# A change to a kernel

A Trainium2 kernel in raw Bass. Each change is traced through the code before it is run; then its result is given, and at the end why.

## The inputs

From the reference program:

~~~python
kernel_name = 'mk_conv_seq_d4_conv_nchw256_r2_39f99b'
~~~

The reference program's inputs, by name, type and shape:

~~~text
x: float32 [32, 128, 32, 32]
L0_conv_weight: float32 [4, 4, 32]
L0_conv_bias: float32 [4, 32]
L1_conv_ln_w: float32 [128]
L1_conv_ln_b: float32 [128]
L1_conv_W_in: float32 [512, 128]
L1_conv_conv_w: float32 [256, 4]
L1_conv_conv_b: float32 [256]
L1_conv_W_x: float32 [40, 256]
L1_conv_W_dt: float32 [256, 8]
L1_conv_b_dt: float32 [256]
L1_conv_A_log: float32 [256, 16]
L1_conv_Dp: float32 [256]
L1_conv_W_out: float32 [128, 256]
L2_conv_Wq: float32 [128, 128]
L2_conv_bq: float32 [128]
L2_conv_Wk: float32 [128, 128]
L2_conv_bk: float32 [128]
L2_conv_Wv: float32 [128, 128]
L2_conv_bv: float32 [128]
L2_conv_gamma: float32 [1]
L3_conv_theta_w: float32 [64, 128]
L3_conv_phi_w: float32 [64, 128]
L3_conv_conv_w: float32 [128, 128]
L3_conv_gamma: float32 [128]
L3_conv_beta: float32 [128]
~~~

## The kernel

This version passes the check below. Parts that the changes do not touch are left out, as marked.

~~~python
from contextlib import ExitStack
import concourse.bass as bass
from concourse import mybir
NB, C, HH, WW = 32, 128, 32, 32
L = HH * WW
F = C // 4
DI = 2 * C
NH = DI // C
NS = 16
KC = 4
DR = C // 16
# ... lines 12 to 21 stand in the diff
GL = GT * 128
EPS0, EPS_LN, EPS_BN = 1e-5, 1e-5, 1e-5
def build(nc, x, w0, b0, ln_w, ln_b, w_in, conv_w, conv_b, w_x, w_dt, b_dt, a_log, dp, w_out,
# ... lines 25 to 29 left out
    ctx = ExitStack()
# ... lines 31 to 52 stand in the diff
        w_k_t = sb("w_k_t", [128, C])
        w_v_t = sb("w_v_t", [128, C])
# ... lines 55 to 58 left out
        dp_diag = sb("dp_diag", [128, NH, 128])
        cvec = sb("cvec", [128, 32])
        neg_a = sb("neg_a", [128, NH, NS])
# ... lines 62 to 65 left out
        c_wb = cvec[:, 26:30]
        sums = sb("sums", [128, NB])
        gram = sb("gram", [128, 128])
# ... lines 69 to 80 left out
        xc = sb("xc", [128, NH, L])
# ... lines 82 to 100 stand in the diff
        ka = sb("ka", [128, L])
# ... lines 102 to 110 left out
        bst = sb("bst", [128, NB, NG // 2, 6])
# ... lines 112 to 125 stand in the diff
            return flat(t).rearrange("p (j n) -> p j n", j=TB)
        S = {}
        def s(name):
            if name not in S:
                S[name] = sem(name)
            return S[name]
# ... lines 132 to 139 stand in the diff
            s(f"fl{k}")
            s(f"out{k}")
# ... lines 142 to 152 stand in the diff
            scaled=NG // 2, out_ok=NG, bn_ok=NG // 2,
# ... lines 154 to 156 left out
        def wait(eng, name, b, k):
            value = b * PER[name] + k
            if isinstance(value, int) and value <= 0:
                return
            eng.wait_ge(S[name], value)
        def at(eng, name, value):
            if isinstance(value, int) and value <= 0:
# ... lines 164 to 172 stand in the diff
            (c_gam, gam.to_broadcast([128, 1])), (c_bng, bn_g), (c_bnb, bn_b), (c_cb, conv_b), (c_bdt, b_dt), (c_dp, dp),
# ... lines 174 to 177 left out
        TILE_AT = [6, 7, 11, 12, 13, 14, 15, 16]
        TILE_STEP = {16 * m + TILE_AT[t]: (m, t) for m in range(2) for t in range(TILES)}
        LATE = 4
        AT_C, AT_X, AT_Z, AT_P = 2, 5, 9, 11
        AT_R, AT_Q, AT_V = 3, 4, 6
        def cols(c):
            return slice(c * CH, (c + 1) * CH)
        mark = {}
        with nc.Block() as block:
            @block.gpsimd
            def _(pool):
                n = [0]
                def link(ins):
                    n[0] += 1
                    ins.then_inc(S["consts_made"], 1)
                    pool.wait_ge(S["consts_made"], n[0])
# ... lines 194 to 196 left out
                link(pool.memset(mask32[:, :], 0.0))
# ... lines 198 to 204 stand in the diff
                mark["consts"] = n[0]
                def front(fb, fc, r):
                    h = {AT_P + 3: 0, AT_P + 4: 1}.get(r)
                    if h is not None:
# ... lines 209 to 211 left out
                        pool.tensor_tensor(delta[:, h, cols(fc)], delta[:, h, cols(fc)], sp_l[:, h, :], ALU.add
                                           ).then_inc(S["delta_ok"], 1)
                        wait(pool, "delta_ok", fb, i)
                        wait(pool, "xc_ok", fb, i)
                        wait(pool, "x1_mm", fb - 1, fc + 1)
# ... lines 217 to 240 stand in the diff
                            if c == 0 and scan:
# ... lines 242 to 254 left out
            def _(dve):
# ... lines 256 to 258 left out
                dve.tensor_scalar(c_nshift, c_mean, -1.0 / L, None, ALU.mult).then_inc(S["mean0"], 1)
                n = [0]
                def link(ins, name="stats_chain"):
                    n[0] += 1
# ... lines 263 to 269 stand in the diff
                for h in range(NH):
# ... lines 271 to 273 left out
                def stat(m):
                    for q in range(2):
                        at(dve, "st_turned", 2 * m + q + 1)
                        at(dve, "st_gram", 2 * m + q - 1)
                        dve.tensor_copy(turned[q], psT[:, q, :]).then_inc(S["st_copied"], 1)
                stat(0)
                with dve.Fori(1, NB) as m:
# ... lines 281 to 287 stand in the diff
                link(dve.reduce_sum(dcov[:, 4:5], sums[:, :], AX))
# ... lines 289 to 291 left out
                dve.wait_ge(S["pe_setup"], 2)
# ... lines 293 to 337 left out
                dve.wait_ge(S["pe_setup"], 3)
                link(dve.tensor_copy(wcol[:, :], psT[:, 1, 0:4]))
                for i in range(4):
# ... lines 341 to 349 stand in the diff
                link(dve.tensor_copy(c_cc, psT[:, 1, 0:1]))
                mark["m0_done"] = n[0]
                def front(fb, fc, r):
                    for h, t in {AT_X + 1: [(0, 1), (0, 2)], AT_X + 3: [(0, 3), (1, 1)],
                                 AT_X + 4: [(1, 2), (1, 3)]}.get(r, []):
                        wait(dve, "tap0", fb, NH * fc + h + 1)
                        wait(dve, "conv", fb, (KC - 1) * (NH * fc + h) + t - 1)
# ... lines 357 to 406 stand in the diff
                        m, t = TILE_STEP[o - 1]
                        i = TILES * m + t
                        sl = i % 2
                        rs = i % (2 * GT)
                        wait(dve, "p_ok", a, i + 1)
                        wait(dve, "av_mm", a, i // GT - 1)
                        dve.reciprocal(rinv[:, rs:rs + 1], rsum[:, sl:sl + 1]).then_inc(S["rinv_ok"], 1)
# ... lines 414 to 448 left out
                def image(b, scan, more, att, late):
                    for c in range(NCH):
                        for r in range(NS):
                            k = NS * c + r
# ... lines 453 to 461 stand in the diff
                                rows(*front_of)
# ... lines 463 to 475 stand in the diff
                                front(*front_of, r)
# ... lines 477 to 504 left out
                        dve.tensor_tensor(fbuf[k], fbuf[k], xbuf[k], ALU.add).then_inc(S["fsum"], 1)
# ... lines 506 to 509 left out
            def _(act):
# ... lines 511 to 530 left out
                def front(fb, fc, r):
# ... lines 532 to 536 left out
                    if r == AT_C + 2:
# ... lines 538 to 540 left out
                        act.activation(rstd[:, :], lnv[:, :], ACT.Exp, scale=-0.5).then_inc(S["rs_ok"], 1)
                    if r == AT_X:
                        for h in range(NH):
                            wait(act, "xi_mm", fb, 2 * fc + h + 1)
                            lo = KC - 1 + fc * CH
                            act.activation(xi[:, h, lo:lo + CH], psT[:, h, :], ACT.Identity, bias=c_wb[:, h:h + 1]
# ... lines 547 to 553 stand in the diff
                    if r == AT_Z:
                        for h in range(NH):
                            wait(act, "conv", fb, (KC - 1) * (NH * fc + h + 1))
                            act.activation(xc[:, h, cols(fc)], xc[:, h, cols(fc)], ACT.Silu).then_inc(S["xc_ok"], 1)
                        for h in range(NH):
                            wait(act, "z_mm", fb, 2 * fc + h + 1)
                            act.activation(sz[:, h, cols(fc)], psT[:, h, :], ACT.Silu, bias=c_wb[:, NH + h:NH + h + 1]
# ... lines 561 to 568 stand in the diff
                        act.activation(sp_e[:, h, :], psT[:, h, :], ACT.Abs, bias=c_bdt[:, h:h + 1]
# ... lines 570 to 572 left out
                    if r in (AT_P + 2, AT_P + 3):
                        h = r - AT_P - 2
                        wait(act, "sp_abs", fb, 2 * fc + h + 1)
# ... lines 576 to 596 stand in the diff
                        i = TILES * m + t
                        for q in range(2):
                            wait(act, "turn", a, 2 * i + q + 1)
                            if t % GT == 0:
                                wait(act, "av_mm", a, i // GT - 1)
# ... lines 602 to 627 left out
                def spread(a, o):
                    if o - 3 in TILE_STEP and TILE_STEP[o - 3][1] % GT == GT - 1:
                        m, t = TILE_STEP[o - 3]
                        i = NG // 2 * m + t // GT
# ... lines 632 to 638 stand in the diff
                            k = NS * c + r
                            now = [(b - 1, k)] if att else []
                            if late and k < LATE:
                                now.append((b - 2, 2 * NS + k))
# ... lines 643 to 650 stand in the diff
                                if r == 1:
# ... lines 652 to 657 stand in the diff
                                spread(a, o)
                            if att and k == AT_R:
                                residual(b - 1, 1)
                            if scan and k == NS + AT_R:
# ... lines 662 to 669 stand in the diff
                            for a, o in now:
                                numer(a, o)
                            if front_of and r == AT_P:
                                front(*front_of, r)
# ... lines 674 to 680 stand in the diff
                with act.Fori(2, NB - 1) as b:
# ... lines 682 to 704 left out
            def _(pe):
                def mm(dst, lhsT, rhs, start=True, stop=True):
                    return pe.matmul(dst, lhsT, rhs, start=start, stop=stop)
                def wide(dst, lhsT, rhs, rows=128):
                    for c in range(NCH):
                        last = mm(dst[0:rows, c, :], lhsT, rhs[:, c * CH:(c + 1) * CH])
                    return last
# ... lines 712 to 718 stand in the diff
                    at(pe, "st_copied", 2 * (m - 1) + q + 1)
                    for j in range(4):
                        last = pe.transpose(psT[:, q, 128 * j:128 * j + 128],
                                            centred[k][:, (4 * q + j) * 128:(4 * q + j + 1) * 128], ident[:, :])
                    last.then_inc(S["st_turned"], 1)
                def st_gram(m, q, start=False, stop=False):
# ... lines 725 to 731 stand in the diff
                        st_turn(m + 1, 1 - k, q)
# ... lines 733 to 744 left out
                last.then_inc(S["pe_setup"], 1)
                pe.wait_ge(S["stats_chain"], mark["mixed"])
                for k in range(4):
# ... lines 748 to 755 stand in the diff
                pe.wait_ge(S["stats_chain"], mark["m0_done"])
                def front(what, fb, fc, att):
# ... lines 758 to 763 left out
                    if what == "gates":
# ... lines 765 to 768 left out
                        for h in range(NH):
                            mm(psT[:, h, :], w_in_t[:, DI + C * h:DI + C * h + C], xn[:, :]).then_inc(S["z_mm"], 1)
                    if what == "steps":
# ... lines 772 to 778 stand in the diff
                        if att:
                            wait(pe, "p_ok", *att["tile7"])
                        mm(psE[:, 0, :], avg[:, :], sq[:, :]).then_inc(S["var_mm"], 1)
                    if what == "inner":
# ... lines 783 to 785 left out
                        for h in range(NH):
                            mm(psT[:, h, :], w_in_t[:, C * h:C * h + C], xn[:, :]).then_inc(S["xi_mm"], 1)
                    if what == "rows":
                        wait(pe, "xc_ok", fb, 2 * fc + 2)
# ... lines 790 to 823 stand in the diff
                    mm(psE[:, 1, :], m0[:, :], xres[:, cols(ch)], stop=False)
                    for h in range(NH):
                        last = mm(psE[:, 1, :], w_out_t[:, h, :], g[:, h, cols(ch)], start=False, stop=(h == NH - 1))
                    last.then_inc(S["x1_mm"], 1)
                def energy(a, m, t, front, scan):
                    i = TILES * m + t
                    queries = (qa, x2)[m]
                    if t == 0:
# ... lines 832 to 835 left out
# ... lines 836 to 842 stand in the diff
                        last = mm(psE[:, c, :], queries[:, 128 * t:128 * t + 128], ka[:, cols(c)])
                    last.then_inc(S["e_mm"], 1)
# ... lines 845 to 871 left out
                def project(a, m, c, front, other):
# ... lines 873 to 883 left out
                    if m == 0:
# ... lines 885 to 889 left out
                        if c == NCH - 1:
                            last.then_inc(S["q_mm"], 1)
                def project_values(a, m, front):
# ... lines 893 to 896 left out
                    for j in range(TB):
# ... lines 898 to 919 stand in the diff
                    for c in range(NCH):
# ... lines 921 to 931 left out
                        for r in range(NS):
# ... lines 933 to 937 left out
                            def work(names):
                                for what in names.split():
                                    if what in FRONT:
                                        if front_of:
# ... lines 942 to 950 stand in the diff
                                    elif what == "residual":
                                        if att and c == 0:
                                            residual(b - 1, 1, front_of, (b - 2, 16) if late else None)
                                        if scan and c == 1:
                                            residual(b, 0, front_of, (b - 1, 8) if att else None)
                                    elif what in ("project0", "project1"):
                                        if att:
                                            project(b - 1, c, int(what == "project1"), front_of, late if c == 0 else scan)
                                    elif what == "project_values":
                                        if att:
                                            project_values(b - 1, c, front_of)
                                    for a, o in now:
                                        if what == "energy" and o in TILE_STEP:
                                            energy(a, *TILE_STEP[o], front_of, scan)
# ... lines 965 to 984 stand in the diff
# ... lines 985 to 989 left out
            def _(sp):
# ... lines 991 to 1002 left out
                def load_x(b):
                    sp.dma_start(xin[:, :], x[bass.ds(b, 1), :, :].rearrange("a c l -> c (a l)")).then_inc(S["x_in"], 16)
# ... lines 1005 to 1011 stand in the diff
                                     ).then_inc(S["f_out"], 16)
                    if att and scan:
                        wait(sp, "x1_mm", b - 1, 2)
                        load_residual(b, 1)
# ... lines 1016 to 1021 stand in the diff
                            load_residual(b + 1, 0)
                    if att:
# ... lines 1024 to 1029 stand in the diff
                    for k in range(SLOTS):
                        at(sp, f"out{k}", 16 * i)
                        sp.dma_start(fbuf[k], images(f_dram, i, k)).then_inc(S[f"fl{k}"], 16)
                        sp.dma_start(xbuf[k], images(x2_dram, i, k)).then_inc(S[f"fl{k}"], 16)
# ... lines 1034 to 1039 stand in the diff
                    image(b, True, True, True, True)
                image(NB - 1, True, False, True, True)
                wait(sp, "x1_mm", NB, 0)
# ... lines 1043 to 1068 left out
        w_in=np.asarray(L1_conv_W_in).T, conv_w=halves(L1_conv_conv_w), conv_b=halves(L1_conv_conv_b)[:, :, 0],
        w_x=halves(np.asarray(L1_conv_W_x).T), w_dt=np.asarray(L1_conv_W_dt).T, b_dt=halves(L1_conv_b_dt)[:, :, 0],
        a_log=halves(L1_conv_A_log), dp=halves(L1_conv_Dp)[:, :, 0], w_out=halves(np.asarray(L1_conv_W_out).T),
        w_q=np.asarray(L2_conv_Wq).T, b_q=col(L2_conv_bq), w_k=np.asarray(L2_conv_Wk).T, b_k=col(L2_conv_bk),
# ... lines 1073 to 1083 left out
~~~

## The check

Each version is built for the chip and then run in the instruction-level simulator with its race detector on. The run must end, and the outputs must be finite and agree with the reference within bounds. A version can fail by a data race, a semaphore race, a deadlock, NaN or inf, wrong values, a read of memory that it has not written, or a refusal by the build. The simulator fills memory that was never written with NaN and refuses most reads of bytes that still belong to an earlier tile. The race detector takes semaphore waits and drains, with what follows from them, as order. Queue order serves between TensorE's matmuls and transposes, except in the row-tile case below; on another engine it does not order a compute instruction's write after an earlier compute instruction's read, whatever the distance. It also counts as data races, when nothing orders them, two engines on one PSUM bank and 32-partition quadrant, reads included; two matmuls from different row tiles of one tiling mode into one bank and quadrant; and two Pool instructions in which different Q7 cores both read or both write the same 16 partitions, the cores being counted from each operand's start partition. A wait on an engine's compute instruction covers its earlier compute instructions. Most reads of SBUF or PSUM bytes last written under another tensor's name are refused, padding included.

## Change 1, to the kernel above

~~~diff
--- before.py
+++ after.py
@@ -12,10 +12,12 @@
 CH = 512
 NCH = L // CH
 BCR = 2 * NS
-NROW = 3 * BCR
+PAIRS = NS // 2
 TB = L // 128
 HD = C // 2
-STEPS = NCH * NS
+STEPS = NCH * NH * PAIRS
+RING = 4
+ADDS = 4
 TILES = TB
 GT = 2
 NG = 2 * TILES // GT
@@ -31,22 +33,22 @@
     with ctx:
         def sb(name, shape, dt=fp32):
             return ctx.enter_context(nc.sbuf_tensor(name, shape, dt))
-        def pb(name, shape):
+        def ps(name, shape):
             return ctx.enter_context(nc.psum_tensor(name, shape, fp32))
         def sem(name):
             return ctx.enter_context(nc.semaphore(name))
         x2_dram = nc.dram_tensor("x2_scratch", [NB, C, L], fp32).ap()
+        bc_dram = nc.dram_tensor("bc_scratch", [NCH, PAIRS, 4 * CH], fp32).ap()
         f_dram = nc.dram_tensor("f_scratch", [NB, C, L], fp32).ap()
         ident = sb("ident", [128, 128])
         mask32 = sb("mask32", [128, 32])
-        sel = sb("sel", [128, BCR, 128], bf16)
         cent = sb("cent", [128, 128])
         avg = sb("avg", [128, 128])
         m0 = sb("m0", [128, 128])
         m0_rows = sb("m0_rows", [128, 128])
         m0c = sb("m0c", [128, 128])
         w_in_t = sb("w_in_t", [128, 2 * DI])
-        w_x_t = sb("w_x_t", [128, NH, NROW + DR])
+        w_x_t = sb("w_x_t", [128, NH, BCR + DR])
         w_dt_t = sb("w_dt_t", [128, DI])
         w_out_t = sb("w_out_t", [128, NH, C])
         w_q_t = sb("w_q_t", [128, C])
@@ -82,19 +84,16 @@
         sz = sb("sz", [128, NH, L])
         sp_e = sb("sp_e", [128, NH, CH])
         sp_l = sb("sp_l", [128, NH, CH])
-        rem = sb("rem", [128, 2, CH])
         dts = sb("dts", [128, CH])
         delta = sb("delta", [128, NH, L])
         du = sb("du", [128, NH, L])
-        bc = sb("bc", [128, L], bf16)
-        mid = sb("mid", [128, CH], bf16)
-        da = sb("da", [128, 2, NH, CH])
-        dbu = sb("dbu", [128, 2, NH, CH])
-        hs = sb("hs", [128, 2, NH, CH])
-        hlast = sb("hlast", [128, NS, NH])
-        cs = sb("cs", [128, 2, CH])
-        pa = sb("pa", [128, 2, NH, CH])
-        pc = sb("pc", [128, NH, CH])
+        rows_out = sb("rows_out", [BCR, CH])
+        rows_all = sb("rows_all", [128, RING, 4, CH])
+        da = sb("da", [128, 2, 2, CH])
+        hs = sb("hs", [128, 2, 2, CH])
+        hlast = sb("hlast", [128, NH, NS])
+        pa = sb("pa", [128, 2, 2, CH])
+        pb = sb("pb", [128, ADDS, CH])
         x1 = sb("x1", [128, L])
         x1g = sb("x1g", [128, L])
         qa = sb("qa", [128, L])
@@ -112,14 +111,16 @@
         mv = sb("mv", [128, 2])
         g = du
         fbuf = [t[:, :, :] for t in (delta, xc)] + [t[:, :, :, :].rearrange("p a h n -> p a (h n)") for t in (hs, da)]
-        xbuf = [t[:, :, :] for t in (du, sz)] + [t[:, :, :, :].rearrange("p a h n -> p a (h n)") for t in (pa, dbu)]
+        xbuf = [t[:, :, :] for t in (du, sz)] + [pa[:, :, :, :].rearrange("p a h n -> p a (h n)"),
+                                                 rows_all[:, 0, :, :].rearrange("p (a h) n -> p a (h n)", a=2)]
         SLOTS = len(fbuf)
         ROUNDS = NB // (2 * SLOTS)
-        psE = pb("psE", [128, 2, CH])
-        psY = pb("psY", [128, NH, CH])
-        psR = pb("psR", [128, CH])
-        psT = pb("psT", [128, 2, CH])
-        psA = pb("psA", [128, CH])
+        psE = ps("psE", [128, 2, CH])
+        psY = ps("psY", [128, CH])
+        psU = ps("psU", [128, CH])
+        psD = ps("psD", [128, CH])
+        psT = ps("psT", [128, 2, CH])
+        psA = ps("psA", [128, CH])
         def flat(t):
             return t[:, :, :].rearrange("p a n -> p (a n)")
         def split(t):
@@ -132,8 +133,10 @@
         for name in ("weights_in", "consts_made", "setup_chain", "mean0", "stats_chain", "stats_act",
                      "st_centred", "st_turned", "st_copied", "st_gram",
                      "x_in", "xr_in0", "xr_in1", "x2_out", "f_out", "fin_chain", "fin_act", "pe_setup",
-                     "fscaled", "fsum"):
+                     "fscaled", "fsum", "rows_stored"):
             s(name)
+        for k in range(RING):
+            s(f"rl{k}")
         for k in range(4):
             s(f"xl{k}")
         for k in range(SLOTS):
@@ -142,11 +145,11 @@
         PER = dict(
             cent_mm=NCH, xcen_ok=NCH, sq_ok=NCH, var_mm=NCH, lnv_ok=NCH, rs_ok=NCH, xn_ok=NCH,
             xi_mm=2 * NCH, xi_ok=2 * NCH, tap0=2 * NCH, conv=2 * (KC - 1) * NCH, z_mm=2 * NCH, z_ok=2 * NCH, xc_ok=2 * NCH,
-            dbl_mm=NCH, dt_ok=NCH, hi_ok=NCH, r1_ok=NCH, midb_ok=NCH, mid_ok=NCH, r2_ok=NCH, low_ok=NCH,
+            dbl_mm=NCH, dt_ok=NCH, rows_ok=NCH,
             dpre_mm=2 * NCH, sp_abs=2 * NCH, sp_relu=2 * NCH, sp_exp=2 * NCH, sp_ln=2 * NCH,
             delta_ok=2 * NCH, du_ok=2 * NCH,
-            b_mm=STEPS, c_mm=STEPS, dbu_ok=STEPS, c_ok=STEPS, da_ok=2 * STEPS, h_ok=2 * STEPS,
-            hlast_ok=NS, prod=STEPS, pair=STEPS // 2, pair_mm=STEPS // 2, g_ok=NCH,
+            u_ok=2 * NCH, dbu_ok=2 * STEPS, da_ok=2 * STEPS, h_ok=2 * STEPS,
+            hlast_ok=STEPS // 2, prod=STEPS, pair=STEPS, pair_mm=STEPS, g_ok=2 * NCH,
             x1_mm=NCH, x1_ok=NCH, x1g_ok=NCH,
             rb_ok=NG, q_mm=1, k_mm=2, v_mm=2, q_ok=1, k_ok=2, v_ok=2,
             e_mm=16, nm_ok=16, p_ok=16, turn=32, pt_ok=32, rinv_ok=16, av_mm=NG,
@@ -164,9 +167,11 @@
                 return
             eng.wait_ge(S[name], value)
         PARAMS = [
-            (w_in_t[:, :], w_in), (w_x_t[:, :, 0:BCR], w_x[:, :, DR:]), (w_x_t[:, :, BCR:2 * BCR], w_x[:, :, DR:]),
-            (w_x_t[:, :, 2 * BCR:NROW], w_x[:, :, DR:]), (w_x_t[:, :, NROW:], w_x[:, :, 0:DR]),
-            (w_dt_t[NROW:NROW + DR, :], w_dt), (w_out_t[:, :, :], w_out), (w_q_t[:, :], w_q), (w_k_t[:, :], w_k),
+            (w_in_t[:, :], w_in), (w_x_t[:, :, BCR:], w_x[:, :, 0:DR]),
+            *((w_x_t[:, h, 0:BCR].rearrange("p (q s j) -> p s q j", s=2, j=2)[:, s_, :, :],
+               w_x[:, h, DR + NS * s_:DR + NS * s_ + NS].rearrange("p (q j) -> p q j", j=2))
+              for h in range(NH) for s_ in range(2)),
+            (w_dt_t[BCR:BCR + DR, :], w_dt), (w_out_t[:, :, :], w_out), (w_q_t[:, :], w_q), (w_k_t[:, :], w_k),
             (w_v_t[:, :], w_v), (th_r[:, :], th_w), (ph_r[:, :], ph_w), (cv_t[:, :], cv_w),
             (neg_a[:, :, :], a_log), (taps[:, :, :], conv_w), (w0s[:, :, :], w0),
             (c_b0, b0), (c_lnw, ln_w), (c_lnb, ln_b), (c_bq, b_q), (c_bk, b_k), (c_bv, b_v),
@@ -198,7 +203,6 @@
                 for q in range(4):
                     link(pool.affine_select(out=mask32[:, :], in_=mask32[:, :], compare_op=ALU.not_equal, fill=1.0,
                                             base=-32 * q, pattern=[[-1, 32]], channel_multiplier=1))
-                link(pool.tensor_copy(sel[:, :, :], mask32[:, :].unsqueeze(2).to_broadcast([128, BCR, 128])))
                 link(pool.memset(avg[:, :], 1.0 / C))
                 link(pool.tensor_tensor(cent[:, :], ident[:, :], avg[:, :], ALU.subtract))
                 link(pool.memset(xi[:, :, 0:KC - 1], 0.0))
@@ -217,24 +221,19 @@
                         pool.tensor_tensor(du[:, h, cols(fc)], delta[:, h, cols(fc)], xc[:, h, cols(fc)], ALU.mult
                                            ).then_inc(S["du_ok"], 1)
                 def products(b, k):
-                    pair, sl = k // 2, k % 2
+                    sl, slot = k % 2, k % RING
+                    h, q = divmod(k % NS, PAIRS)
                     wait(pool, "h_ok", b, 2 * k + 2)
-                    wait(pool, "c_ok", b, k + 1)
-                    c_all = cs[:, sl, :].unsqueeze(1).to_broadcast([128, NH, CH])
-                    if k % 2 == 0:
-                        wait(pool, "pair_mm", b, pair - 1)
-                        pool.tensor_tensor(pa[:, pair % 2, :, :], hs[:, sl, :, :], c_all, ALU.mult
-                                           ).then_inc(S["prod"], 1)
-                    else:
-                        wait(pool, "pair", b, pair)
-                        pool.tensor_tensor(pc[:, :, :], hs[:, sl, :, :], c_all, ALU.mult
-                                           ).then_inc(S["prod"], 1)
+                    wait(pool, "pair", b, k - 1)
+                    at(pool, f"rl{slot}", (b * (STEPS // RING) + k // RING + 1) * 16)
+                    pool.tensor_tensor(pa[:, sl, :, :], hs[:, sl, :, :], rows_all[:, slot, 2:4, :], ALU.mult
+                                       ).then_inc(S["prod"], 1)
                     if k < NS:
-                        pool.tensor_copy(hlast[:, k, :], hs[:, sl, :, CH - 1]).then_inc(S["hlast_ok"], 1)
-                    if k % 2 == 1:
-                        wait(pool, "prod", b, k + 1)
-                        pool.tensor_tensor(pa[:, pair % 2, :, :], pa[:, pair % 2, :, :], pc[:, :, :], ALU.add
-                                           ).then_inc(S["pair"], 1)
+                        pool.tensor_copy(hlast[:, h, 2 * q:2 * q + 2], hs[:, sl, :, CH - 1]).then_inc(S["hlast_ok"], 1)
+                    wait(pool, "prod", b, k + 1)
+                    wait(pool, "pair_mm", b, k - ADDS + 1)
+                    pool.tensor_tensor(pb[:, k % ADDS, :], pa[:, sl, 0, :], pa[:, sl, 1, :], ALU.add
+                                       ).then_inc(S["pair"], 1)
                 def image(b, scan, more):
                     for c in range(NCH):
                         for r in range(NS):
@@ -263,7 +262,7 @@
                     ins.then_inc(S[name], 1)
                     dve.wait_ge(S[name], n[0])
                 dve.wait_ge(S["pe_setup"], 1)
-                link(dve.tensor_copy(c_wb, psY[:, 0, 0:4]))
+                link(dve.tensor_copy(c_wb, psY[:, 0:4]))
                 link(dve.tensor_scalar(tp_t[:, :], psA[:, 0:C], float(C) ** -0.5, None, ALU.mult))
                 link(dve.tensor_scalar(w_in_t[:, :], w_in_t[:, :], c_lnw, None, ALU.mult))
                 link(dve.tensor_scalar(neg_a[:, :, :], neg_a[:, :, :], -1.0, None, ALU.mult))
@@ -281,7 +280,7 @@
                     stat(m)
                 dve.wait_ge(S["st_gram"], 2 * NB)
                 dve.wait_ge(S["st_centred"], NB)
-                link(dve.tensor_copy(gram[:, :], psR[:, 0:128]))
+                link(dve.tensor_copy(gram[:, :], psD[:, 0:128]))
                 for j in range(4):
                     link(dve.tensor_tensor(gram[:, 32 * j:32 * j + 32], gram[:, 32 * j:32 * j + 32], mask32[:, :], ALU.mult))
                     link(dve.reduce_sum(dcov[:, j:j + 1], gram[:, 32 * j:32 * j + 32], AX))
@@ -341,9 +340,9 @@
                     link(dve.tensor_scalar(m0[:, 32 * i:32 * i + 32], mask32[:, :], wcol[:, i:i + 1], None, ALU.mult))
                 mark["m0"] = n[0]
                 dve.wait_ge(S["pe_setup"], 4)
-                link(dve.tensor_tensor(c_c0, c_b0, psY[:, 0, 0:1], ALU.subtract))
+                link(dve.tensor_tensor(c_c0, c_b0, psY[:, 0:1], ALU.subtract))
                 link(dve.tensor_tensor(c_c0g, c_c0, c_gbv, ALU.add))
-                link(dve.tensor_copy(m0_rows[:, :], psY[:, 1, 0:128]))
+                link(dve.tensor_copy(m0_rows[:, :], psU[:, 0:128]))
                 mark["m0_rows"] = n[0]
                 dve.wait_ge(S["pe_setup"], 5)
                 link(dve.tensor_copy(m0c[:, :], psT[:, 0, 0:128]))
@@ -357,50 +356,37 @@
                         dve.scalar_tensor_tensor(out=xc[:, h, cols(fc)], in0=xi[:, h, fc * CH + t:fc * CH + t + CH],
                                                  scalar=taps[:, h, t:t + 1], in1=xc[:, h, cols(fc)],
                                                  op0=ALU.mult, op1=ALU.add).then_inc(S["conv"], 1)
-                    if r == AT_Z + 2:
-                        wait(dve, "r1_ok", fb, fc + 1)
-                        dve.tensor_copy(mid[2 * BCR:NROW, :], rem[2 * BCR:NROW, 0, :]).then_inc(S["mid_ok"], 1)
-                    if r == AT_Z + 3:
-                        wait(dve, "mid_ok", fb, fc + 1)
-                        dve.tensor_tensor(rem[2 * BCR:NROW, 1, :], rem[2 * BCR:NROW, 0, :], mid[2 * BCR:NROW, :],
-                                          ALU.subtract).then_inc(S["r2_ok"], 1)
-                    if r == AT_Z + 4:
-                        wait(dve, "r2_ok", fb, fc + 1)
-                        dve.tensor_copy(bc[2 * BCR:NROW, cols(fc)], rem[2 * BCR:NROW, 1, :]).then_inc(S["low_ok"], 1)
                 def normed(fb, fc):
                     wait(dve, "rs_ok", fb, fc + 1)
                     wait(dve, "xcen_ok", fb, fc + 1)
                     dve.tensor_tensor(xn[:, :], xcen[:, :], rstd[:, :], ALU.mult).then_inc(S["xn_ok"], 1)
                 def rows(fb, fc):
                     wait(dve, "dbl_mm", fb, fc + 1)
-                    dve.tensor_copy(dts[NROW:NROW + DR, :], psE[NROW:NROW + DR, 0, :]).then_inc(S["dt_ok"], 1)
-                    wait(dve, "hi_ok", fb, fc + 1)
-                    dve.tensor_tensor(rem[0:NROW, 0, :], psE[0:NROW, 0, :], bc[0:NROW, cols(fc)], ALU.subtract
-                                      ).then_inc(S["r1_ok"], 1)
-                def inputs(b, k):
-                    ch, sl = k // NS, k % 2
-                    wait(dve, "b_mm", b, k + 1)
-                    if k % NS == 0:
-                        wait(dve, "du_ok", b, NH * (ch + 1))
-                    wait(dve, "h_ok", b, 2 * (k - 1))
-                    dve.tensor_tensor(dbu[:, sl, :, :], psR[:, :].unsqueeze(1).to_broadcast([128, NH, CH]),
-                                      du[:, :, cols(ch)], ALU.mult).then_inc(S["dbu_ok"], 1)
-                def scans(b, k):
-                    ch, n_ = divmod(k, NS)
-                    sl = k % 2
-                    wait(dve, "prod", b, k - 1)
-                    wait(dve, "hlast_ok", b, min(k - 1, NS))
-                    if ch:
-                        wait(dve, "hlast_ok", b, n_ + 1)
-                    wait(dve, "dbu_ok", b, k + 1)
-                    for h in range(NH):
-                        wait(dve, "da_ok", b, 2 * k + h + 1)
-                        dve.tensor_tensor_scan(hs[:, sl, h, :], da[:, sl, h, :], dbu[:, sl, h, :],
-                                               hlast[:, n_, h:h + 1] if ch else 0.0, ALU.mult, ALU.add
-                                               ).then_inc(S["h_ok"], 1)
-                def gate(b, ch):
-                    wait(dve, "pair_mm", b, NS // 2 * (ch + 1))
-                    dve.tensor_tensor(g[:, :, cols(ch)], psY[:, :, :], sz[:, :, cols(ch)], ALU.mult
+                    dve.tensor_copy(dts[BCR:BCR + DR, :], psE[BCR:BCR + DR, 0, :]).then_inc(S["dt_ok"], 1)
+                def scans(b, k, j):
+                    ch, r = divmod(k, NS)
+                    h, q = divmod(r, PAIRS)
+                    sl, slot = k % 2, k % RING
+                    if q == 0 and j == 0:
+                        wait(dve, "du_ok", b, NH * ch + h + 1)
+                        wait(dve, "dbu_ok", b, 2 * k)
+                        dve.tensor_copy(psU[:, :], du[:, h, cols(ch)]).then_inc(S["u_ok"], 1)
+                        wait(dve, "u_ok", b, NH * ch + h + 1)
+                    if j == 0:
+                        at(dve, f"rl{slot}", (b * (STEPS // RING) + k // RING + 1) * 16)
+                        wait(dve, "prod", b, k - 1)
+                        wait(dve, "hlast_ok", b, k - 1 if k < NS else r + 1)
+                    wait(dve, "h_ok", b, 2 * k + j)
+                    dve.tensor_tensor(psD[:, :], rows_all[:, slot, j, :], psU[:, :], ALU.mult).then_inc(S["dbu_ok"], 1)
+                    wait(dve, "dbu_ok", b, 2 * k + j + 1)
+                    wait(dve, "da_ok", b, 2 * k + j + 1)
+                    n_ = 2 * q + j
+                    dve.tensor_tensor_scan(hs[:, sl, j, :], da[:, sl, j, :], psD[:, :],
+                                           hlast[:, h, n_:n_ + 1] if ch else 0.0, ALU.mult, ALU.add
+                                           ).then_inc(S["h_ok"], 1)
+                def gate(b, ch, h):
+                    wait(dve, "pair_mm", b, NS * ch + PAIRS * (h + 1))
+                    dve.tensor_tensor(g[:, h, cols(ch)], psY[:, :], sz[:, h, cols(ch)], ALU.mult
                                       ).then_inc(S["g_ok"], 1)
                 def normalise(a, o):
                     if o - 1 in TILE_STEP:
@@ -453,9 +439,9 @@
                             now = [(b - 1, k)] if att else []
                             if late and k < LATE:
                                 now.append((b - 2, 2 * NS + k))
+                            front_of = (b, 1) if c == 0 and scan else (b + 1, 0) if c == 1 and more else None
                             if scan:
-                                inputs(b, k)
-                            front_of = (b, 1) if c == 0 and scan else (b + 1, 0) if c == 1 and more else None
+                                scans(b, k, 0)
                             if front_of and r == AT_C + 3:
                                 normed(*front_of)
                             if front_of and r == AT_Z + 2:
@@ -463,13 +449,15 @@
                             for a, o in now:
                                 normalise(a, o)
                             if att and k == 2:
-                                gate(b - 1, 1)
+                                gate(b - 1, 1, 1)
                             if scan and k == NS + 2:
-                                gate(b, 0)
+                                gate(b, 0, 1)
+                            if scan and r == PAIRS + 2:
+                                gate(b, c, 0)
                             if front_of and r == AT_Z:
                                 front(*front_of, r)
                             if scan:
-                                scans(b, k)
+                                scans(b, k, 1)
                             if att and k == AT_Q + 1:
                                 query(b - 1)
                             if front_of and r != AT_Z:
@@ -547,7 +535,7 @@
                                            ).then_inc(S["xi_ok"], 1)
                     if r in (AT_X, AT_X + 1):
                         h = r - AT_X
-                        wait(act, "pair_mm", fb - 1, NS // 2 * (fc + 1))
+                        wait(act, "pair_mm", fb - 1, NS * (fc + 1))
                         wait(act, "xi_ok", fb, 2 * fc + h + 1)
                         act.activation(xc[:, h, cols(fc)], xi[:, h, fc * CH:fc * CH + CH], ACT.Identity,
                                        bias=c_cb[:, h:h + 1], scale=taps[:, h, 0:1]).then_inc(S["tap0"], 1)
@@ -561,8 +549,8 @@
                                            ).then_inc(S["z_ok"], 1)
                     if r == AT_Z + 1:
                         wait(act, "dbl_mm", fb, fc + 1)
-                        act.activation(bc[0:NROW, cols(fc)], psE[0:NROW, 0, :], ACT.Copy).then_inc(S["hi_ok"], 1)
-                        act.preload_act_table_set("natural_log_exp_and_others")
+                        at(act, "rows_stored", (fb * NCH + fc) * 16)
+                        act.activation(rows_out[:, :], psE[0:BCR, 0, :], ACT.Copy).then_inc(S["rows_ok"], 1)
                     if r in (AT_P, AT_P + 1):
                         h = r - AT_P
                         wait(act, "dpre_mm", fb, 2 * fc + h + 1)
@@ -576,21 +564,15 @@
                         act.activation(sp_e[:, h, :], sp_e[:, h, :], ACT.Exp, scale=-1.0).then_inc(S["sp_exp"], 1)
                         wait(act, "sp_exp", fb, 2 * fc + h + 1)
                         act.activation(sp_l[:, h, :], sp_e[:, h, :], ACT.Ln, bias=1.0).then_inc(S["sp_ln"], 1)
-                def middle(fb, fc):
-                    wait(act, "r1_ok", fb, fc + 1)
-                    act.activation(bc[BCR:2 * BCR, cols(fc)], rem[BCR:2 * BCR, 0, :], ACT.Copy).then_inc(S["midb_ok"], 1)
                 def decay(b, k):
-                    ch, n = divmod(k, NS)
-                    for h in range(NH):
-                        if n == 0:
-                            wait(act, "delta_ok", b, NH * ch + h + 1)
-                        wait(act, "h_ok", b, 2 * (k - 2) + h + 1)
-                        act.activation(da[:, k % 2, h, :], delta[:, h, cols(ch)], ACT.Exp,
-                                       scale=neg_a[:, h, n:n + 1]).then_inc(S["da_ok"], 1)
-                def c_row(b, k):
-                    wait(act, "c_mm", b, k + 1)
-                    wait(act, "prod", b, k - 1)
-                    act.activation(cs[:, k % 2, :], psR[:, :], ACT.Copy).then_inc(S["c_ok"], 1)
+                    ch, r = divmod(k, NS)
+                    h, q = divmod(r, PAIRS)
+                    if q == 0:
+                        wait(act, "delta_ok", b, NH * ch + h + 1)
+                    for j in range(2):
+                        wait(act, "h_ok", b, 2 * (k - 2) + j + 1)
+                        act.activation(da[:, k % 2, j, :], delta[:, h, cols(ch)], ACT.Exp,
+                                       scale=neg_a[:, h, 2 * q + j:2 * q + j + 1]).then_inc(S["da_ok"], 1)
                 def turned_out(a, o):
                     if o - 1 in TILE_STEP:
                         m, t = TILE_STEP[o - 1]
@@ -632,7 +614,7 @@
                         wait(act, "av_mm", a, i + 1)
                         wait(act, "out_ok", a, i)
                         act.activation(rb[:, :], psA[:, GL:2 * GL], ACT.Copy).then_inc(S["rb_ok"], 1)
-                BEFORE_DECAY = (AT_C + 2, AT_Z + 1, AT_P + 1)
+                BEFORE_DECAY = (AT_C + 2, AT_P + 1)
                 def image(b, scan, more, att, late):
                     for c in range(NCH):
                         for r in range(NS):
@@ -643,8 +625,6 @@
                             front_of = (b, 1) if c == 0 and scan else (b + 1, 0) if c == 1 and more else None
                             if att and r == AT_Q + 1:
                                 key(b - 1, c)
-                            if scan:
-                                c_row(b, k)
                             if att and r == AT_V + 1:
                                 value(b - 1, c)
                             for a, o in now:
@@ -652,6 +632,8 @@
                                     turned_out(a, o)
                             if front_of and r in BEFORE_DECAY:
                                 front(*front_of, r)
+                            if front_of and r == AT_Z + 1:
+                                act.preload_act_table_set("natural_log_exp_and_others")
                             if scan and (k < STEPS - 1 or more):
                                 decay(*((b, k + 1) if k < STEPS - 1 else (b + 1, 0)))
                             for a, o in now:
@@ -662,8 +644,6 @@
                                 residual(b, 0)
                             if front_of and r not in BEFORE_DECAY and r != AT_P:
                                 front(*front_of, r)
-                            if front_of and r == AT_Z + 2:
-                                middle(*front_of)
                             for a, o in now:
                                 if r != 1:
                                     turned_out(a, o)
@@ -674,7 +654,7 @@
                 for r in range(NS):
                     front(0, 0, r)
                     if r == AT_Z + 1:
-                        middle(0, 0)
+                        act.preload_act_table_set("natural_log_exp_and_others")
                 decay(0, 0)
                 image(0, True, True, False, False)
                 image(1, True, True, True, False)
@@ -712,7 +692,7 @@
                 pe.wait_ge(S["weights_in"], 16 * len(PARAMS))
                 pe.wait_ge(S["consts_made"], mark["consts"])
                 for e in range(4):
-                    last = mm(psY[:, 0, e:e + 1], w_in_t[:, 128 * e:128 * e + 128], c_lnb)
+                    last = mm(psY[:, e:e + 1], w_in_t[:, 128 * e:128 * e + 128], c_lnb)
                 mm(psA[:, 0:C], ph_r[:, :], th_r[:, :]).then_inc(S["pe_setup"], 1)
                 def st_turn(m, k, q):
                     at(pe, "st_centred", m + 1)
@@ -725,7 +705,7 @@
                     at(pe, "st_copied", 2 * m + q + 1)
                     for j in range(4):
                         blk = turned[q][:, 128 * j:128 * j + 128]
-                        last = mm(psR[:, 0:128], blk, blk, start=start and j == 0, stop=stop and j == 3)
+                        last = mm(psD[:, 0:128], blk, blk, start=start and j == 0, stop=stop and j == 3)
                     last.then_inc(S["st_gram"], 1)
                 def stat(m, k, start=False):
                     for q in range(2):
@@ -748,8 +728,8 @@
                     last = mm(psT[32 * k:32 * k + 32, 1, 0:4], ident[0:32, 0:32], q0[:, 52 + 4 * k:56 + 4 * k])
                 last.then_inc(S["pe_setup"], 1)
                 pe.wait_ge(S["stats_chain"], mark["m0"])
-                pe.transpose(psY[:, 1, 0:128], m0[:, :], ident[:, :])
-                mm(psY[:, 0, 0:1], m0[:, :], c_mean).then_inc(S["pe_setup"], 1)
+                pe.transpose(psU[:, 0:128], m0[:, :], ident[:, :])
+                mm(psY[:, 0:1], m0[:, :], c_mean).then_inc(S["pe_setup"], 1)
                 pe.wait_ge(S["stats_chain"], mark["m0_rows"])
                 mm(psT[:, 0, 0:128], m0_rows[:, :], cent[:, :])
                 mm(psT[:, 1, 0:1], cent[:, :], c_c0).then_inc(S["pe_setup"], 1)
@@ -772,7 +752,7 @@
                         wait(pe, "dt_ok", fb, fc + 1)
                         wait(pe, "z_ok", fb, 2 * fc + 2)
                         for h in range(NH):
-                            mm(psT[:, h, :], w_dt_t[NROW:NROW + DR, C * h:C * h + C], dts[NROW:NROW + DR, :]
+                            mm(psT[:, h, :], w_dt_t[BCR:BCR + DR, C * h:C * h + C], dts[BCR:BCR + DR, :]
                                ).then_inc(S["dpre_mm"], 1)
                     if what == "variance":
                         wait(pe, "sq_ok", fb, fc + 1)
@@ -790,34 +770,21 @@
                         if att:
                             wait(pe, "p_ok", *att["tile1"])
                         for h in range(NH):
-                            last = mm(psE[0:NROW + DR, 0, :], w_x_t[:, h, :], xc[:, h, cols(fc)],
+                            last = mm(psE[0:BCR + DR, 0, :], w_x_t[:, h, :], xc[:, h, cols(fc)],
                                       start=(h == 0), stop=(h == NH - 1))
                         last.then_inc(S["dbl_mm"], 1)
-                def b_row(b, k):
-                    ch, n_ = divmod(k, NS)
-                    if n_ == 0:
-                        wait(pe, "low_ok", b, ch + 1)
-                        wait(pe, "midb_ok", b, ch + 1)
-                    wait(pe, "c_ok", b, k)
-                    mm(psR[:, :], sel[0:NROW, n_, :], bc[0:NROW, cols(ch)]).then_inc(S["b_mm"], 1)
-                def c_row(b, k):
-                    ch, n_ = divmod(k, NS)
-                    wait(pe, "dbu_ok", b, k + 1)
-                    mm(psR[:, :], sel[0:NROW, NS + n_, :], bc[0:NROW, cols(ch)]).then_inc(S["c_mm"], 1)
                 def sum_states(b, k):
-                    pr, h = k // 2 - 1, k % 2
-                    ch, q = divmod(pr, NS // 2)
-                    if q == 0 and h == 0:
-                        wait(pe, "g_ok", b, ch)
-                    wait(pe, "pair", b, pr + 1)
-                    last = mm(psY[:, h, :], ident[:, :], pa[:, pr % 2, h, :], start=(q == 0), stop=(q == NS // 2 - 1))
-                    if h == 1:
-                        last.then_inc(S["pair_mm"], 1)
+                    group, q = divmod(k, PAIRS)
+                    if q == 0:
+                        wait(pe, "g_ok", b, group)
+                    wait(pe, "pair", b, k + 1)
+                    mm(psY[:, :], ident[:, :], pb[:, k % ADDS, :], start=(q == 0), stop=(q == PAIRS - 1)
+                       ).then_inc(S["pair_mm"], 1)
                 def skip_term(b, ch, h):
                     wait(pe, "xc_ok", b, NH * ch + h + 1)
-                    mm(psY[:, h, :], dp_diag[:, h, :], xc[:, h, cols(ch)], start=False, stop=False)
+                    mm(psY[:, :], dp_diag[:, h, :], xc[:, h, cols(ch)], start=False, stop=False)
                 def residual(b, ch, front, late):
-                    wait(pe, "g_ok", b, ch + 1)
+                    wait(pe, "g_ok", b, NH * (ch + 1))
                     at(pe, f"xr_in{ch}", 16 * (b + 1))
                     if late:
                         wait(pe, "p_ok", *late)
@@ -836,7 +803,7 @@
                         if m == 1 and scan:
                             wait(pe, "x1g_ok", a + 1, 1)
                     if t == 2 and front:
-                        for name in ("hi_ok", "dt_ok", "r1_ok"):
+                        for name in ("rows_ok", "dt_ok"):
                             wait(pe, name, front[0], front[1] + 1)
                     wait(pe, "p_ok", a, i)
                     for c in range(NCH):
@@ -898,22 +865,22 @@
                         last = mm(split(psT)[:, j, :], src[:, 128 * j:128 * j + 128], w[:, :])
                     last.then_inc(S["v_mm"], 1)
                 ORDER = [
-                    ("weigh", "energy", "turn add"),
-                    ("weigh", "turn", "add"),
-                    ("centre", "weigh", "weigh_rest add"),
-                    ("", "residual", "add variance"),
-                    ("", "project0", "add project1"),
-                    ("", "add", "inner"),
-                    ("", "energy", "project_values add"),
-                    ("", "energy", "turn add"),
-                    ("", "skip0", "turn add"),
-                    ("gates", "add", "weigh"),
-                    ("weigh", "rows", "add"),
-                    ("", "add energy", "steps"),
-                    ("", "energy", "turn skip1 add"),
-                    ("", "energy", "turn add"),
-                    ("weigh", "energy", "turn add"),
-                    ("weigh", "energy", "turn add"),
+                    "energy turn add weigh0",
+                    "weigh1 turn add",
+                    "centre weigh0 weigh1 add",
+                    "residual add variance",
+                    "project0 add project1",
+                    "add inner",
+                    "energy project_values add",
+                    "energy turn add",
+                    "skip0 turn add",
+                    "gates add weigh0",
+                    "weigh1 rows add",
+                    "add energy steps",
+                    "energy turn skip1 add",
+                    "energy turn add",
+                    "energy turn add weigh0",
+                    "weigh1 energy turn add",
                 ]
                 FRONT = ("centre", "variance", "inner", "gates", "rows", "steps")
                 def image(b, scan, more, att, late):
@@ -942,9 +909,9 @@
                                             front(what, *front_of, need)
                                     elif what == "add":
                                         if scan and k >= 2:
-                                            sum_states(b, k)
+                                            sum_states(b, k - 2)
                                         elif att and k < 2:
-                                            sum_states(b - 1, STEPS + k)
+                                            sum_states(b - 1, STEPS + k - 2)
                                     elif what in ("skip0", "skip1"):
                                         if scan:
                                             skip_term(b, c, int(what == "skip1"))
@@ -965,20 +932,12 @@
                                         if what == "turn" and o - 1 in TILE_STEP:
                                             turn(a, *TILE_STEP[o - 1], front_of)
                                         for half in range(2):
-                                            last_tile = o - 2 - (half if what == "weigh" else 0)
-                                            if (what == "weigh" or what == "weigh_rest" and half) and last_tile in TILE_STEP and TILE_STEP[last_tile][1] % GT == GT - 1:
+                                            last_tile = o - 2 - (half if r != 2 else 0)
+                                            if what == f"weigh{half}" and last_tile in TILE_STEP and TILE_STEP[last_tile][1] % GT == GT - 1:
                                                 values(a, *TILE_STEP[last_tile], half)
-                            before, between, after = ORDER[r]
-                            work(before)
-                            if scan:
-                                c_row(b, k)
-                            work(between)
-                            if scan and (k < STEPS - 1 or more):
-                                b_row(*((b, k + 1) if k < STEPS - 1 else (b + 1, 0)))
-                            work(after)
+                            work(ORDER[r])
                 for what in FRONT:
                     front(what, 0, 0, None)
-                b_row(0, 0)
                 image(0, True, True, False, False)
                 image(1, True, True, True, False)
                 with pe.Fori(2, NB - 1) as b:
@@ -1005,7 +964,28 @@
                 def load_residual(b, c):
                     sp.dma_start(xres[:, cols(c)], x[bass.ds(b, 1), :, cols(c)].rearrange("a c l -> c (a l)")
                                  ).then_inc(S[f"xr_in{c}"], 16)
+                def store_rows(b, ch):
+                    wait(sp, "rows_ok", b, ch + 1)
+                    sp.dma_start(bc_dram[ch, :, :].rearrange("q (s n) -> (q s) n", s=4), rows_out[:, :]
+                                 ).then_inc(S["rows_stored"], 16)
+                def load_rows(b, k):
+                    ch, r = divmod(k, NS)
+                    free = b * STEPS + k - RING + 1
+                    if r == 0:
+                        at(sp, "rows_stored", (b * NCH + ch + 1) * 16)
+                        free = (b * RING + 1) * (STEPS // RING) + k - RING + 1 - STEPS // RING
+                    at(sp, "prod", free)
+                    q = r % PAIRS
+                    sp.dma_start(rows_all[:, k % RING, :, :].rearrange("p s n -> p (s n)"),
+                                 bc_dram[ch, q:q + 1, :].to_broadcast([128, 4 * CH])).then_inc(S[f"rl{k % RING}"], 16)
                 def image(b, scan, more, att, late):
+                    def ahead(first, last):
+                        for k in range(first, last + 1):
+                            if scan and k < STEPS:
+                                load_rows(b, k)
+                            elif scan and more:
+                                load_rows(b + 1, k - STEPS)
+                    ahead(3, 8)
                     if late:
                         wait(sp, "bn_ok", b - 2, NG // 2)
                         sp.dma_start(f_dram[bass.ds(b - 2, 1), :, :].rearrange("a c l -> c (a l)"), fa[:, :]
@@ -1016,6 +996,10 @@
                     if more:
                         wait(sp, "cent_mm", b, 2)
                         load_x(b + 1)
+                    ahead(9, 14)
+                    if scan:
+                        store_rows(b, 1)
+                    ahead(15, 23)
                     if scan:
                         wait(sp, "x1_mm", b, 1)
                         if more:
@@ -1024,6 +1008,10 @@
                         wait(sp, "out_ok", b - 1, NG // 2)
                         sp.dma_start(x2_dram[bass.ds(b - 1, 1), :, :].rearrange("a c l -> c (a l)"), x2[:, :]
                                      ).then_inc(S["x2_out"], 16)
+                    ahead(24, 30)
+                    if more:
+                        store_rows(b + 1, 0)
+                    ahead(31, 34)
                 def images(dram, i, k):
                     return dram[bass.ds(2 * (i * SLOTS + k), 2), :, :].rearrange("a c l -> c a l")
                 def load_fin(i):
@@ -1034,6 +1022,9 @@
                 load_x(0)
                 load_residual(0, 0)
                 load_residual(0, 1)
+                store_rows(0, 0)
+                for k in range(3):
+                    load_rows(0, k)
                 image(0, True, True, False, False)
                 image(1, True, True, True, False)
                 with sp.Fori(2, NB - 1) as b:
~~~

### Trace

1. Hunks in order.
- Constants: `NROW` goes, `PAIRS=8`, `RING=4` and `ADDS=4` come, and `STEPS` stays 32.
- Buffers: `sel`, `rem`, `bc`, `mid`, `dbu`, `cs` and `pc` go; `rows_out`, `rows_all`, `pb` and DRAM `bc_dram` come. `da`, `hs`, `pa` and `hlast` get new axes.
- `xbuf[3]` moves to `rows_all` slot 0. PSUM: `psY` shrinks to one bank, `psR` goes, `psU` and `psD` come.
- Semaphores `rows_stored`, `rl0..3`, `rows_ok` and `u_ok`; several `PER` counts change.
- `PARAMS`: `w_x_t` columns interleaved, `w_dt_t` at partition 32.
- Pool: `products` rewritten. DVE: setup reads, `rows`, `scans`, `gate`, the image order.
- ACT: `rows_out` copy, `decay` per pair, table preload moved.
- PE: setup targets, `b_row`/`c_row` removed, `sum_states` per pair, `ORDER` flattened.
- SP: `store_rows`, `load_rows`, `ahead`.

2. Space and banks. PSUM: `psE` 2, `psY` 1, `psU` 1, `psD` 1, `psT` 2, `psA` 1, which is 8 of 8. In SBUF `rows_all` adds 32 KiB and `pb` 8 KiB; `sel` gave back 8 KiB, `dbu` 8, `cs`, `rem` and `pc` 4 each, and smaller ones more. The total cannot be formed from the printed lines.

3. Operand legality. `psD = rows_all * psU` has one PSUM input; the scan takes `da` from SBUF and `psD` from PSUM; `gate` takes `psY` and `sz`. The Trainium skill's PSUM page allows one PSUM tensor input to VectorE, with 4-byte writes, and all are fp32. In `products` Pool touches only `hs`, `rows_all`, `pa`, `pb` and `hlast`, all SBUF.

4. Row layout. Column q*4+s*2+j of `w_x_t` takes input DR+16s+2q+j, so partition 4q+0..1 is B and 4q+2..3 is C. `"q (s n) -> (q s) n"` with s=4 puts these four rows together; DVE reads slot j and Pool reads 2:4. They agree. The dt rows land at 32..39, which `w_dt_t[BCR:...]` matches.

5. Does reading `psE` bank 0 from ACT and DVE at once collide? ACT reads partitions 0..31 and DVE 32..39: two quadrants, so no. Before bank 0 is rewritten, `energy` at t==2 waits for `rows_ok` and `dt_ok`. At startup `variance` for (0,1) at k=3 follows `sum_states(0,1)`, whose `pair` depends on `da_ok` from ACT after `front(0,0,..)`. What `centre` writes is left out.

6. Ring. Load k waits `prod >= 32b+k-3`, so products(k-4) has run; that needed `h_ok`, hence DVE's read of the slot is finished. Count on `rl{slot}`: k=0 gives 16, k=4 gives 32, b=1 k=0 gives 9*16=144, which is 8 earlier loads plus one. The odd `free` for r==0 reduces to the same b*32+k-3. One load per semaphore is in flight.

7. DRAM rows. Load k=16 waits `rows_stored` (2b+2)*16, posted by `store_rows(b,1)`. `store_rows(b+1,0)` follows load 30, which waited for prod 27, so chunk 0 loads have landed. ACT waits for 16*(2fb+fc) before rewriting `rows_out`. Closed.

8. Does SP block the scan? Loads to 8 precede `bn_ok`, `x1_mm` (PE k=3) and `cent_mm` (k=2). Loads to 14 precede `rows_ok` (ACT r=10). Loads to 23 precede `x1_mm` b,1 (PE k=19) and `out_ok`. Load 34 needs prod 31, that is products(b,30). No cycle shows.

9. `sum_states` and `gate`. Groups of 8: sums 0..7 run at k=2..9, and `gate(b,0,0)` at k=10 waits `pair_mm` 8. Group 1's first sum waits `g_ok` 1. skip0 at r=8 falls in group 0 and skip1 at r=12 in group 1. Waits for gates 2, 3 and 4 are `pair_mm` 16, 24 and 32. Consistent.

10. `pa`/`pb` reuse. The `pa[k%2]` write waits `pair` k-1, so add k-2 is done. The `pb` write waits `pair_mm` k-3, so sum k-4 is done. Closed.

11. `psU` and `psD` on DVE. The copy to `psU` waits `dbu_ok` 2k, covering its last reader; `psD` is rewritten after `h_ok` 2k+j. Closed.

12. `hs` reuse. Readers of `hs[:, sl]` on Pool are the multiply and then, for k<16, `pool.tensor_copy(hlast[:, h, 2*q:2*q + 2], hs[:, sl, :, CH - 1])`, which follows that multiply and increments `hlast_ok`. Is the copy awaited before the slot is overwritten two steps later? The line is `wait(dve, "hlast_ok", b, k - 1 if k < NS else r + 1)`.
- k=2: `prod` 1 and `hlast_ok` 1, so copy 0 is done. Good.
- k=15: `hlast_ok` 14, so copies 0..13 are done. Good.
- k=16: slot 0, last read by copy 14, needs 15. The wait is r+1 = 1. `prod` is 15, posted by multiply 14, which stands before copy 14.
- k=17: slot 1, copy 15, needs 16; the wait is 2, with `prod` 16 posted before copy 15.
The removed code had `min(k - 1, NS)` besides the `n_ + 1` wait, which gave 15 and 16 here.

13. Could another wait cover copy 14 before `scans(b,16,0)`? `du_ok` at k=16 asks for 3, the chunk 1 h=0 product, which Pool's `front` issues at r=AT_P+3=14. In Pool's image loop the line after `for r` is `if c == 0 and scan:`, the front branch; the `products` call is in left-out lines after it, so `du_ok` 3 precedes products(b,14). `da_ok` 33 leads to `delta_ok` 3 from the same place, and `h_ok` 29. `rl0` for load 16 leads to prod 13 and `rows_stored`. The only later Pool signal, `pair` 15, reaches PE `sum_states(b,14)`, but DVE next waits on it at `gate`, k=18. Nothing closes it.

14. The scan writes all of `hs[:, 0, 0, :]`, column 511 included, while copy 14 reads column 511. DVE and Pool are different engines, and a wait on multiply 14 covers only earlier Pool work. Image 0 already has this; no attention work is there to supply an order.

15. Weighing. The ring, DRAM and PSUM accesses close. The unordered write of `hs` at steps 16 and 17 against the `hlast` copies 14 and 15 is present on every image, whatever the timing. The values may well come out right, but the detector should report a data race first. Left-out Pool lines are the remaining doubt.

Verdict before the run: it fails with a data race (chance of passing: 10 in 100).

### Result

The version failed with a data race.

~~~text
RaceCondition: Single-core race (core 0)
WRITE(hs) without proper synchronization with prior op READ(hs) which is Pool instruction #65, but this WRITE is only synchronized with Pool instructions through #64.
Prior Instruction I-210 :  PL TensorCopy out=[dt.float32@hlast_set+28:[[32, 128], [1, 2]]] in=[dt.float32@hs_set+511:[[2048, 128], [512, 2]]]  update:S[hlast_ok]++1
Current Instruction I-2007 : DVE TensorScalarPtr wait:S[da_ok]>=33 out=[dt.float32@hs_set:[[2048, 128], [1, 512]]] in=[dt.float32@da_set:[[2048, 128], [1, 512]], dt.float32@hlast_set:[[32, 128], [1, 1]], dt.float32@psD_set:[[512, 128], [1, 512]]] op0=AluOpType.mult reverse0=False op1=AluOpType.add reverse1=False apply_transpose=False is_tensor_scalar_addr=False is_scalar_tensor_tensor=True is_tensor_tensor_scan=True negate_second_output=False  update:S[h_ok]++1
~~~

## Trying a fix

Step 12 found it. I-2007, waiting `da_ok`>=33, is the first scan of k=16; I-210, Pool #65, is copy 14 (`hlast` offset 28, `hs` offset 511). Pool #64 is the multiply that posts `prod` 15. Restoring `min(k - 1, NS)` demands copies 14 and 15 and still covers r+1.

~~~diff
--- before.py
+++ after.py
@@ -376,5 +376,5 @@
                         at(dve, f"rl{slot}", (b * (STEPS // RING) + k // RING + 1) * 16)
                         wait(dve, "prod", b, k - 1)
-                        wait(dve, "hlast_ok", b, k - 1 if k < NS else r + 1)
+                        wait(dve, "hlast_ok", b, min(k - 1, NS))
                     wait(dve, "h_ok", b, 2 * k + j)
                     dve.tensor_tensor(psD[:, :], rows_all[:, slot, j, :], psU[:, :], ALU.mult).then_inc(S["dbu_ok"], 1)
~~~

The wait becomes 15 at k=16 and 16 from k=17 on, so both `hs` slots are free of their `hlast` copies, and every needed carry is present. The copies follow multiplies already awaited through `prod`, with no wait between, so no deadlock arises and no buffer grows. The remaining risk is a second fault that the first one hid, in the row ring, in `psE` ordering or in left-out lines; the printed ring, `pa`, `pb` and PSUM counts close. Chance of passing: 80 in 100.

The patched version passed the check.

The pass confirms that the restored count cures the race at steps 16 and 17 and that no second fault met the check; the patched version was not run on a chip. The wait adds order only where the scan would overwrite an `hs` slot still being read. It gives up only the overlap of those steps' multiplies and scans on DVE with copies 14 and 15, and the row ring and pair layout stay whole.

## Why change 1 failed

The rule comes from the check: a wait on an engine's compute instruction covers its earlier compute instructions, not later ones, so a wait on a multiply says nothing of the copy behind it. Before the change, `min(k - 1, NS)` beside the `n_ + 1` wait protected these lines.

The Trainium skill's architecture page calls unsynchronised access by two engines a real hazard. The copy is short, while column 511 comes last in the scan, so whether a chip would return wrong values is unclear (not run).

The trace in hindsight. The forecast before the run was right, by the reported cause: step 12 named the short wait and both copies.

Step 13 has a false statement, "The only later Pool signal, `pair` 15". `prod` 16 also follows copy 14, as do the `delta_ok` and `du_ok` counts of 4 from `front` at r=15. DVE asks for none of them at k=16 (`du_ok` is 3, `da_ok` leads to `delta_ok` 3), so the conclusion stands.

Step 13's order of `front` before `products` rested on left-out lines; the message's "through #64" agrees with its conclusion. Step 2's space total stayed open, but the build got as far as the race check. The patched version passed, so the check found no second fault behind the first, which agrees with step 15's view that the ring, DRAM and PSUM accesses close.

To carry over. When a wait count is rewritten for a reused buffer slot, list every reader of that slot and check the count at the phase boundary: here `r + 1` served the carried state that the scan reads, but no longer the copy still reading the slot.
